# A change to a kernel

A Trainium2 kernel in raw Bass. Each change is traced through the code before it is run; then its result is given, and at the end why.

## The inputs

From the reference program:

~~~python
kernel_name = 'mk_flamingo_gated_d4_seqx_r8_5355d6'
~~~

The reference program's inputs, by name, type and shape:

~~~text
x: float32 [2, 256, 512]
ctx_4096: float32 [2, 512, 512]
g_xattn: float32 [4]
g_ffn: float32 [4]
L0_xattn_Wq: float32 [512, 4096]
L0_xattn_Wk: float32 [512, 512]
L0_xattn_Wv: float32 [512, 512]
L0_xattn_Wo: float32 [4096, 512]
L0_ffn_W_org: float32 [512, 512]
L0_ffn_lora_down: float32 [8, 512, 64]
L0_ffn_lora_up: float32 [8, 64, 512]
L0_ffn_lora_keys: float32 [8, 128]
L0_ffn_Wq: float32 [128, 512]
L1_xattn_Wq: float32 [1536, 512]
L1_xattn_Wk: float32 [384, 512]
L1_xattn_Wv: float32 [384, 512]
L1_xattn_Wo: float32 [512, 1536]
L1_ffn_route_w: float32 [8, 512]
L1_ffn_A: float32 [8, 16, 512]
L1_ffn_Bw: float32 [8, 512, 16]
L2_xattn_Wq: float32 [512, 512]
L2_xattn_Wk: float32 [512, 128]
L2_xattn_Wv: float32 [512, 128]
L2_xattn_Wo: float32 [512, 512]
L2_ffn_gate_w: float32 [1376, 512]
L2_ffn_up_w: float32 [1376, 512]
L2_ffn_down_w: float32 [512, 1376]
L2_ffn_gate_a: float32 [16, 512]
L2_ffn_gate_b: float32 [1376, 16]
L2_ffn_up_a: float32 [16, 512]
L2_ffn_up_b: float32 [1376, 16]
L2_ffn_down_a: float32 [16, 1376]
L2_ffn_down_b: float32 [512, 16]
L3_xattn_x1_scale: float32 [1]
L3_xattn_x1_zp: float32 [1]
L3_xattn_x2_scale: float32 [1]
L3_xattn_x2_zp: float32 [1]
L3_ffn_w_gate: float32 [1376, 512]
L3_ffn_w_up: float32 [1376, 512]
L3_ffn_w_down: float32 [512, 1376]
~~~

## The kernel

This version passes the check below. Parts that the changes do not touch are left out, as marked.

~~~python
from contextlib import ExitStack
import concourse.bass as bass
from concourse import mybir
ALU = mybir.AluOpType
ACT = mybir.ActivationFunctionType
AX = mybir.AxisListType
F32 = mybir.dt.float32
# ... lines 8 to 14 stand in the diff
KT = D // P
B = 2
ROWS = 512
RT = ROWS // P
CTX = 512
S = CTX + ROWS // B
VT = S // P
HI, LO = 0, 1
PAIRS = ((HI, HI), (HI, LO), (LO, HI))
FH = 1376
FT = -(-FH // P)
FPAD = FT * P
QCH = 3 * FT
MXB = 32
NQ = D // MXB
RNE = 1.5 * 2.0 ** 23
# ... lines 31 to 33 left out
class Count:
    def __init__(self, sem):
        self.sem, self.n, self.it, self.per = sem, 0, None, 0
    def enter(self, it, per):
        self.it, self.per, self.base, self.n = it, per, self.n, 0
    def leave(self, trips):
        assert self.n == self.per, (self.sem, self.n, self.per)
        self.n, self.it = self.base + trips * self.per, None
    def at(self, n):
        return n if self.it is None else self.it * self.per + (self.base + n)
    def inc(self, instruction):
        instruction.then_inc(self.sem, 1)
        self.n += 1
        return self.n
    def wait(self, engine, n=None):
        engine.wait_ge(self.sem, self.at(self.n if n is None else n))
class Attention:
    def __init__(self, tag, heads, kv, hd, tiles, first_tile, before):
        self.tag, self.heads, self.kv, self.hd = tag, heads, kv, hd
        self.g = heads // kv
        self.items = RT * heads
        self.pairs = self.items // 2
        self.scale = float(hd) ** -0.5
        inner, last = {}, {}
# ... lines 58 to 80 left out
        self.place = {j: i + 1 for i, j in enumerate(order)}
        assert len(self.place) == len(order) == 3 * kv + 3 * kv + heads + RT * heads
        self.bank = {j: 7 for j in order}
# ... lines 84 to 87 left out
        self.bank[self.tail[0]], self.bank[self.tail[1]] = 3, 6
# ... lines 89 to 112 left out
        self.before = before.after if before else dict.fromkeys(count, 0)
        self.after = {n: self.before[n] + count[n] for n in count}
A0 = Attention("l0", 32, 4, 128, (2, 5, 8, 11, 18, 21, 24, 27), 0, None)
A1 = Attention("l1", 16, 4, 96, (2, 5, 10), 8, A0)
def build(nc, t, out):
    with ExitStack() as ctx:
        sems = {}
        def sem(name):
            if name not in sems:
                sems[name] = ctx.enter_context(nc.semaphore(name))
            return sems[name]
        def sb(name, shape, dt=F32, scope=ctx):
            return scope.enter_context(nc.sbuf_tensor(name, shape, dt))
        ps = ctx.enter_context(nc.psum_tensor("ps", [P, 8, 512], F32))
        w3gu = nc.dram_tensor("w3gu", (2, FPAD, D), BF16, kind="Internal").ap()
        w3d = nc.dram_tensor("w3d", (D, FPAD), BF16, kind="Internal").ap()
        def bank(b, n=512, p=P):
            return ps[0:p, b, 0:n]
        ident = sb("ident", [P, P])
        x = sb("x", [P, RT, D])
        xT = sb("xT", [P, 2, KT, ROWS], F32R)
# ... lines 134 to 136 left out
        mv = sb("mv", [P, RT, 2])
        vare = sb("vare", [P, RT])
        rstd = sb("rstd", [P, RT])
        neghalf = sb("neghalf", [P, RT])
        one = sb("one", [P, 1])
        dve_seq = Count(sem("dve_seq"))
        rows_and_turned = sb("rows_and_turned", [P, 2, RT * D])
        xn = rows_and_turned[:, 0].rearrange("p (r n) -> p r n", r=RT)
        xTf = rows_and_turned[:, 1].rearrange("p (k n) -> p k n", k=KT)
        early = ExitStack()
        ctxT = sb("ctxT", [P, 2, KT, B * CTX], F32R, early)
        with ExitStack() as grp:
# ... lines 149 to 158 left out
            with ExitStack() as g2:
                vv0 = sb("vv0", [P, 2, B * VT, 2 * A0.hd], F32R, g2)
                worg = sb("worg", [P, KT, D], F32, g2)
                fwq = sb("fwq", [P, KT, P], F32, g2)
                w3a = sb("w3a", [P, 3 * D], F32, g2)
                fkeys = sb("fkeys", [P, 8], F32, g2)
# ... lines 165 to 177 left out
            w3scale = spare[:, 6 * D + 6 * NQ:6 * D + 6 * NQ + 3 * NQ // 2].bitcast(BF16)
# ... lines 179 to 192 stand in the diff
            coef = sb("coef", [B, 8], F32, grp)
# ... lines 194 to 200 stand in the diff
            wb = sb("wb", [P, D], F32, grp)
            top = sb("top", [P, RT, 1], F32, grp)
# ... lines 203 to 228 left out
        wdT = sb("wdT", [P, FT, D], BF16)
        identb = sb("identb", [P, P], BF16)
        amax = sb("amax", [P, 3, 64])
        minv = sb("minv", [P, 64])
        gate16 = sb("gate16", [P, 1])
# ... lines 234 to 246 stand in the diff
            fh = sb("fh", [P, D], F32, grp)
            f2gb3 = sb("f2gb3", [96, FT, 2, P], F32R, grp)
# ... lines 249 to 251 left out
            f2daT = sb("f2daT", [16, ROWS], F32, grp)
            zeros = sb("zeros", [P, D], F32R, grp)
# ... lines 254 to 260 stand in the diff
            h8 = sb("h8", [P, FPAD], F8, grp)
# ... lines 262 to 269 stand in the diff
            v.sem_inc(sem("layer_done"), 1)
        def add_to_x(r, b, gate, counter):
            nc.vector.scalar_tensor_tensor(x[:, r, :], bank(b), tg[:, gate:gate + 1], x[:, r, :],
                                           ALU.mult, ALU.add).then_inc(counter, 1)
# ... lines 274 to 281 left out
            nc.vector.tensor_scalar(vare[:], mv[:, :, 1], 1e-5, None, ALU.add).then_inc(sem("ln_var"), 1)
            v.wait_ge(sem("ln_rstd"), 1)
            for r in range(RT):
                nc.vector.tensor_scalar(xn[:, r, :], x[:, r, :], mv[:, r, 0:1], rstd[:, r:r + 1],
                                        ALU.subtract, ALU.mult).then_inc(sem("rows_ready"), 1)
        def ln_row(s, r):
            return 1 + RT * (s - 1) + r + 1
# ... lines 289 to 296 left out
            nc.vector.tensor_scalar(vare[:, r:r + 1], mv[:, r, 1:2], 1e-5, None, ALU.add).then_inc(sem("ln_var"), 1)
        def ln_row_out(v, s, r):
            v.wait_ge(sem("ln_rstd"), ln_row(s, r))
            nc.vector.tensor_scalar(xn[:, r, :], x[:, r, :], mv[:, r, 0:1], rstd[:, r:r + 1],
                                    ALU.subtract, ALU.mult).then_inc(sem("rows_ready"), 1)
# ... lines 302 to 308 left out
            g.wait_ge(sem("ln_var"), 1)
            g.wait_ge(sem("const"), 4)
            nc.gpsimd.tensor_tensor(rstd[:], vare[:], neghalf[:], ALU.pow).then_inc(sem("ln_rstd"), 1)
        def ln_pool(g, s):
            for r in range(RT):
                g.wait_ge(sem("ln_var"), ln_row(s, r))
                nc.gpsimd.tensor_tensor(rstd[:, r:r + 1], vare[:, r:r + 1], neghalf[:, r:r + 1],
                                        ALU.pow).then_inc(sem("ln_rstd"), 1)
# ... lines 317 to 321 left out
            pe.wait_ge(sem("rows_ready"), RT * u + r + 1)
# ... lines 323 to 328 left out
        def turn_between(pe, u, work):
            turn_row(pe, u, 0)
            for r in range(RT):
                if r + 1 < RT:
                    turn_row(pe, u, r + 1)
                pe.wait_ge(sem("xT_hi"), RT * u + r + 1)
                work(r)
        def turn_act(a, u, plain=False, which=range(RT)):
            for r in which:
                a.wait_ge(sem("turned"), RT * u + r + 1)
# ... lines 339 to 351 stand in the diff
        def per_block(ap):
            return ap.unsqueeze(2).to_broadcast([ap.shape[0], ap.shape[1], MXB])
        def att_wait(engine, A, name, n):
            if A.before[name] + n > 0:
                engine.wait_ge(sem(f"att_{name}"), A.before[name] + n)
        def att_sp(sp, A, u, between=None):
            def load_weights(n):
                if n in (0, A0.stored):
                    sp.wait_ge(sem("xT_hi"), RT * u + RT)
# ... lines 361 to 363 left out
            def store_weights(n):
                sp.wait_ge(sem("w3_done"), n * 4 + 4)
                gate_up = w3gu.rearrange("w (f p) n -> p f w n", p=P)
                down = w3d.rearrange("(k p) (f c) -> p f k c", p=P, c=P)
# ... lines 368 to 372 left out
            for j, entry in enumerate(A.stream):
# ... lines 374 to 395 left out
                else:
                    sp.dma_start(to[0:A.hd], t[f"{A.tag}_wo"][h]).then_inc(arrived, 16)
                if j == 2 and between:
                    between()
# ... lines 400 to 405 stand in the diff
                nc.gpsimd.tensor_tensor(w3turn[:], one[:], one[:], ALU.mult)
                nc.gpsimd.tensor_scalar(w3y[:], w3y[:], 6.0, -6.0, ALU.min, ALU.max).then_inc(sem("w3_done"), 1)
                g.wait_ge(sem("w3_done"), n * 4 + 1)
                nc.gpsimd.tensor_tensor(w3y[:], w3y[:], w3a[:], ALU.add).then_inc(sem("w3_done"), 1)
# ... lines 410 to 416 left out
            for j, entry in enumerate(A.stream):
                w, h, part = entry
                n = KT * A.hd
                if w == "k":
                    dst, src = wk[:, :, 0:n], raw[:, j % 2, 0:n]
                    att_wait(g, A, "w_full", A.place["K", h - 1, 1] if h else 0)
# ... lines 423 to 428 stand in the diff
                else:
                    dst, src = wo[0:A.hd, h % 2], raw[0:A.hd, j % 2, :]
                    att_wait(g, A, "w_full", A.place["O", h - 2, RT - 1] if h >= 2 else 0)
# ... lines 432 to 437 left out
                if entry in A.round_after:
                    round_weights(A.round_after[entry])
                if A is A1 and entry == ("o", 6, 0):
# ... lines 441 to 446 stand in the diff
            b, j = divmod(c, 3)
            return values_of[A][:, part, b * VT + 2 * j:b * VT + 2 * j + 2, :]
        def att_pe(pe, A, u):
            hd = A.hd
            vv = values_of[A]
            def wait(name, n):
                att_wait(pe, A, name, n)
# ... lines 454 to 552 left out
            pe.wait_ge(sem("xT_lo"), (u // 2 + 1) * RT)
# ... lines 554 to 582 left out
            def wait(name, n):
                att_wait(a, A, name, n)
# ... lines 585 to 624 left out
        def att_dve(v, A, gate):
            hd = A.hd
            def wait(name, n):
                att_wait(v, A, name, n)
# ... lines 629 to 709 left out
            for r in range(RT):
                what = ("O", A.heads - 1, r)
# ... lines 712 to 726 stand in the diff
                                    pattern=[[1, D]], channel_multiplier=-64).then_inc(sem("f0_member"), 1)
# ... lines 728 to 809 stand in the diff
                ln_row_dve(v, 2, r, sem("added"), 0 * RT + r + 1)
        def mlp1_sp(sp):
            att_wait(sp, A1, "w_full", A1.place["K", A1.kv - 1, 1])
# ... lines 813 to 864 left out
                add_to_x(r, 4 + r, 3, sem("added"))
                ln_row_dve(v, 4, r, sem("added"), 1 * RT + r + 1)
# ... lines 867 to 878 left out
            g.wait_ge(sem("layer_done"), 3)
# ... lines 880 to 923 left out
                pe.wait_ge(sem("xT_lo"), 2 * RT + r + 1)
# ... lines 925 to 1171 left out
            v.sem_inc(sem("rows_ready"), RT)
# ... lines 1173 to 1175 left out
                add_to_x(r, 4 + r, 4, sem("added"))
                ln_row_dve(v, 5, r, sem("added"), 2 * RT + r + 1)
        SHIFT = 6
        def mx_fp6(v, out, src, q8, slot, parts):
            nb = src.shape[1] // MXB
            peak = amax[:, slot]
            top = 7.5 * 2.0 ** -SHIFT
# ... lines 1183 to 1204 stand in the diff
# ... lines 1205 to 1212 left out
            sp.wait_ge(sem("layer_done"), 5)
# ... lines 1214 to 1245 left out
                f2_split_lo(g, "wd", n)
# ... lines 1247 to 1256 stand in the diff
                f2_split_lo(g, "wg", n)
                f2_split_lo(g, "wd", n)
        col_banks = (7, 4)
        def att3_columns_pe(pe, b):
# ... lines 1261 to 1268 stand in the diff
            pe.wait_ge(sem("xT_lo"), 4 * RT)
# ... lines 1270 to 1336 left out
            a.wait_ge(sem("layer_done"), 5)
            nc.scalar.activation(thrice(f2a[:, HI]), f2a_raw[:].unsqueeze(2).to_broadcast([P, KT, 3, 32]),
                                 ACT.Copy).then_inc(sem("f2_a_hi"), 1)
        def mlp2_loop_act(a):
            a.wait_ge(sem("f2_aT_full"), 1)
            nc.scalar.activation(f2aT[:], bank(7, 512, 96), ACT.Copy).then_inc(sem("f2_aT"), 1)
# ... lines 1343 to 1352 stand in the diff
                if j >= 2:
                    a.wait_ge(sem("f2_down"), j - 1)
                nc.scalar.activation(f2h[:, j % 2, HI], fh[:], ACT.Copy).then_inc(sem("f2_hi"), 1)
                if j + 2 < FT:
                    f2_split_hi(a, "wg", j + 2)
                if j + 1 < FT:
# ... lines 1359 to 1369 stand in the diff
            nc.vector.tensor_tensor(thrice(f2a[:, LO]), f2a_raw[:].unsqueeze(2).to_broadcast([P, KT, 3, 32]),
                                    thrice(f2a[:, HI]).bitcast(F32), ALU.subtract).then_inc(sem("f2_a_split"), 1)
        def consts3_dve(v):
            v.wait_ge(sem("l3_sz"), 16)
            two = sz[:].rearrange("p (a b) -> p a b", b=2)
            dve_seq.inc(nc.vector.reciprocal(inv[:], two[:, :, 0]))
            dve_seq.inc(nc.vector.tensor_scalar(zc[:, 0:2], two[:, :, 1], -1.0, 128.0, ALU.mult, ALU.add))
# ... lines 1377 to 1389 stand in the diff
                dve_seq.inc(nc.vector.tensor_scalar(ctxn[:], ctxn[:], inv[:, 1:2], sz[:, 3:4], ALU.mult, ALU.add))
# ... lines 1391 to 1397 left out
        def mlp2_dve(v):
# ... lines 1399 to 1401 left out
            for j in range(FT):
# ... lines 1403 to 1406 left out
                nc.vector.tensor_tensor(fh[:], bank(5), fe[:], ALU.mult).then_inc(sem("f2_h"), 1)
                v.wait_ge(sem("f2_hi"), j + 1)
                nc.vector.tensor_tensor(f2h[:, j % 2, LO], fh[:], f2h[:, j % 2, HI].bitcast(F32),
# ... lines 1410 to 1511 stand in the diff
                for k in range(KT):
# ... lines 1513 to 1515 left out
            def gate_up(r):
                pe.wait_ge(sem("m3_xT"), r + 1)
                for w in range(2):
# ... lines 1519 to 1527 stand in the diff
                            last = nc.tensor.matmul(flat(3 * w)[:, lo:hi], xqT[:, k, r * P:(r + 1) * P],
                                                    wguT[:, w, k, lo:hi], start=(k == 0), stop=(k == KT - 1))
# ... lines 1530 to 1552 stand in the diff
            gate_up(0)
# ... lines 1554 to 1560 left out
        def mlp3_act(a):
# ... lines 1562 to 1566 left out
            def exps(r):
                a.wait_ge(sem("m3_gate"), r + 1)
                if r:
# ... lines 1570 to 1585 stand in the diff
                    exps(r + 2)
        H_PARTS = [(0, 8 * P, "m3_hq"), (8 * P, FPAD, "m3_hq")]
# ... lines 1588 to 1594 stand in the diff
                v.wait_ge(sem("m3_up"), r + 1)
                nc.vector.scalar_tensor_tensor(mh[:], me[:], 16.0, flat(3), ALU.mult,
                                               ALU.mult).then_inc(sem("m3_h"), 1)
                v.wait_ge(sem("m3_h"), r + 1)
                if r >= 2:
                    v.wait_ge(sem("m3_hturned"), 2 * (r - 1))
# ... lines 1601 to 1612 stand in the diff
            hidden(1)
            add(0)
# ... lines 1615 to 1676 left out
        def _(a):
            for b in range(B):
                a.wait_ge(sem(f"ctx_loaded{b}"), 16)
                nc.scalar.activation(ctxT[:, HI, :, b * CTX:(b + 1) * CTX], ctxraw[:, :, b * CTX:(b + 1) * CTX],
                                     ACT.Copy).then_inc(sem("ctx_hi"), 1)
            a.wait_ge(sem("gates_loaded"), 16)
# ... lines 1683 to 1690 stand in the diff
            a.wait_ge(sem("w3_stored"), 32 * A1.stored)
            turn_act(a, 3, plain=True)
# ... lines 1693 to 1701 left out
            turn_act(a, 5, plain=True)
# ... lines 1703 to 1709 stand in the diff
            def split_context(b):
                cols = slice(b * CTX, (b + 1) * CTX)
# ... lines 1712 to 1803 left out
~~~

## The check

Each version is built for the chip and then run in the instruction-level simulator with its race detector on. The run must end, and the outputs must be finite and agree with the reference within bounds. A version can fail by a data race, a semaphore race, a deadlock, NaN or inf, wrong values, a read of memory that it has not written, or a refusal by the build. The simulator fills memory that was never written with NaN and refuses most reads of bytes that still belong to an earlier tile.

## Change 1, to the kernel above

~~~diff
--- before.py
+++ after.py
@@ -8,7 +8,6 @@
 F32R = mybir.dt.float32r
 BF16 = mybir.dt.bfloat16
 U32 = mybir.dt.uint32
-U16 = mybir.dt.uint16
 F8 = mybir.dt.float8e4
 P = 128
 D = 512
@@ -179,14 +178,22 @@
             w3o = spare[:, 6 * D + 8 * NQ:6 * D + 8 * NQ + 3 * D // 2].bitcast(BF16)
             small = spare[:, 6 * D + 8 * NQ + 3 * D // 2:]
             nmax, rsum, rden, w3turn = small[:, 0:32], small[:, 32:64], small[:, 64:96], small[:, 96:97]
+            with ExitStack() as g2:
+                sb("kept8", [P, 2, B * VT, 2 * A0.hd], F32, g2)
+                worg_lo = sb("worg_lo", [P, KT, D], F32R, g2)
             values_of = {A0: vv0, A1: vv1}
+        with ExitStack() as grp:
+            sb("kept7", [P, 4, 512], F32, grp)
+            worg_hi = sb("worg_hi", [P, KT, D], F32R, grp)
         with ExitStack() as grp:
             sb("kept0", [P, 12, 512], F32, grp)
             ctxraw = sb("ctxraw", [P, KT, B * CTX], F32, grp)
         with ExitStack() as grp:
-            sb("kept", [P, 12, 512], F32, grp)
+            sb("kept", [P, 16, 512], F32, grp)
             down = sb("down", [P, KT, D], F32, grp)
             up = sb("up", [P, KT, D], F32, grp)
+            downs = sb("downs", [P, 2, KT, D], F32R, grp)
+            ups = sb("ups", [P, 2, KT, D], F32R, grp)
             msum = sb("msum", [P, KT, B], F32, grp)
             qc = sb("qc", [P, B], F32, grp)
             soft = sb("soft", [B, 16], F32, grp)
@@ -194,7 +201,7 @@
             coefT = sb("coefT", [8, B], F32, grp)
             member = sb("member", [8, D], F32, grp)
             spread = sb("spread", [P, KT, B], F32, grp)
-            hT = sb("hT", [P, KT, ROWS], F32, grp)
+            hT = sb("hT", [P, 2, KT, ROWS], F32R, grp)
         with ExitStack() as grp:
             sb("kept1", [P, 2, 512], F32, grp)
             wa = sb("wa", [P, KT, 136], F32, grp)
@@ -234,13 +241,11 @@
         sz = sb("sz", [P, 4])
         inv = sb("inv", [P, 2])
         zc = sb("zc", [P, 4])
+        zs = sb("zs", [P, 4])
         q2b = sb("q2b", [P, 2 * KT, D], BF16)
         q1b = sb("q1b", [P, RT, D], BF16)
-        pick = sb("pick", [P, 66], BF16)
-        unshift = sb("unshift", [P, 1])
-        zrow = sb("zrow", [33, 2])
-        lnt = sb("lnt", [P, 3, 2 * RT])
-        peak2 = sb("peak2", [P, 3, 64, 2], BF16)
+        onesb = sb("onesb", [P, P], BF16)
+        rowc = sb("rowc", [P, RT])
         with ExitStack() as grp:
             ctxn = sb("ctxn", [P, 2 * KT, D], F32, grp)
             fe = sb("fe", [P, D], F32, grp)
@@ -254,7 +259,7 @@
             f2h = sb("f2h", [P, 2, 2, D], F32R, grp)
         with ExitStack() as grp:
             q1T = sb("q1T", [P, KT, ROWS], BF16, grp)
-            colz = sb("colz", [33, B, D], F32, grp)
+            colc = sb("colc", [P, B, D], F32, grp)
             xqT = sb("xqT", [P, KT, ROWS], BF16, grp)
             me = sb("me", [P, FPAD], F32, grp)
             mh = sb("mh", [P, FPAD], F32, grp)
@@ -262,8 +267,6 @@
             x8 = sb("x8", [P, D], F8, grp)
             hq = sb("hq", [P, 2, FPAD], BF16, grp)
             hqT = sb("hqT", [P, FT, P], BF16, grp)
-            rowz = sb("rowz", [33, RT, P], F32, grp)
-        act_seq = Count(sem("act_seq"))
         block = ctx.enter_context(nc.Block())
         def layer_done(v, counter, value):
             v.wait_ge(counter, value)
@@ -339,13 +342,13 @@
                 to = (xTf if plain else xT[:, HI])[:, :, r * P:(r + 1) * P]
                 nc.scalar.activation(to, bank(TURN_BANK.get(u, 0) + r).rearrange("p (k c) -> p k c", k=KT),
                                      ACT.Copy).then_inc(sem("xT_hi"), 1)
-        def turn_dve(v, u, which=range(RT)):
+        def turn_dve(v, u, which=range(RT), done="xT_lo"):
             for r in which:
                 v.wait_ge(sem("xT_hi"), RT * u + r + 1)
                 nc.vector.tensor_tensor(xT[:, LO, :, r * P:(r + 1) * P],
                                         bank(TURN_BANK.get(u, 0) + r).rearrange("p (k c) -> p k c", k=KT),
                                         xT[:, HI, :, r * P:(r + 1) * P].bitcast(F32),
-                                        ALU.subtract).then_inc(sem("xT_lo"), 1)
+                                        ALU.subtract).then_inc(sem(done), 1)
         EXP = 0x7F800000
         def blocks(ap):
             return ap.rearrange("p (b c) -> p b c", c=MXB)
@@ -400,6 +403,7 @@
             for entry, n in late:
                 if entry not in A.split:
                     store_weights(n)
+        base_after = {("o", h, 0): k for k, h in enumerate((22, 24, 25, 27))}
         def att_pool(g, A, layer_norm):
             def round_weights(n):
                 g.wait_ge(sem("w3_step"), n * 3 + 3)
@@ -423,6 +427,8 @@
                 elif w == "v":
                     dst, src = wv[:, :, part * n:(part + 1) * n], raw[:, j % 2, 0:n]
                     att_wait(g, A, "w_full", A.place["V", h - 2, 5] if h else 0)
+                    if A is A1 and h == 0 and part == 0:
+                        g.wait_ge(sem("f0_small"), 1)
                 elif w == "q":
                     dst, src = wq[:, h % 2, :, 0:n], raw[:, j % 2, 0:n]
                     att_wait(g, A, "w_full", A.place["Q", h - 2, 0] if h >= 2 else 0)
@@ -441,6 +447,16 @@
                     att2_split_pool(g, l2wkv, l2wkv_raw, "l2_wkv", 1)
                 if A is A1 and entry == ("o", 13, 0):
                     att2_split_pool(g, l2wq, l2wq_raw, "l2_wq", 2)
+                if A is A0 and entry in base_after:
+                    k = base_after[entry]
+                    if k == 0:
+                        att_wait(g, A, "w_full", A.place["V", 2, 5])
+                        g.wait_ge(sem("f0_worg"), 16)
+                    nc.gpsimd.tensor_tensor(worg_hi[:, k, :], worg[:, k, :], one[:].to_broadcast([P, D]),
+                                            ALU.mult).then_inc(sem("f0_worg_hi"), 1)
+                    g.wait_ge(sem("f0_worg_hi"), k + 1)
+                    nc.gpsimd.tensor_tensor(worg_lo[:, k, :], worg[:, k, :], worg_hi[:, k, :].bitcast(F32),
+                                            ALU.subtract).then_inc(sem("f0_worg_lo"), 1)
                 if j == 2:
                     layer_norm()
         def values_tile(A, part, pair, c):
@@ -712,15 +728,24 @@
                 if what in A.tail:
                     job(what)
                 ln_row_dve(v, s, r, sem("att_w"), A.before["w"] + A.place[what])
+                if A is A0 and r >= 2:
+                    turn_dve(v, 1, [r - 2], "f0_xT_lo")
         def mlp0_early_sp(sp):
             for dst, name in ((worg, "f0_worg"), (fwq, "f0_wq")):
                 sp.dma_start(dst[:], t[name].rearrange("(k p) n -> p k n", p=P)).then_inc(sem(name), 16)
             sp.dma_start(fkeys[:], t["f0_keys"]).then_inc(sem("f0_keys"), 16)
         def mlp0_sp(sp):
-            sp.wait_ge(sem("layer_done"), 1)
+            att_wait(sp, A0, "scores", A0.items)
             for dst, name in ((down, "f0_down"), (up, "f0_up")):
                 sp.dma_start(dst[:], t[name].rearrange("(k p) n -> p k n", p=P)).then_inc(sem(name), 16)
+        def mlp0_weight_lo(g, dst, raw_weights, name):
+            g.wait_ge(sem(f"{name}_hi"), 1)
+            nc.gpsimd.tensor_tensor(dst[:, LO].rearrange("p k n -> p (k n)"),
+                                    raw_weights[:].rearrange("p k n -> p (k n)"),
+                                    dst[:, HI].bitcast(F32).rearrange("p k n -> p (k n)"),
+                                    ALU.subtract).then_inc(sem(f"{name}_lo"), 1)
         def mlp0_pool(g):
+            mlp0_weight_lo(g, downs, down, "f0_down")
             nc.gpsimd.memset(member[:], 1.0).then_inc(sem("f0_member"), 1)
             g.wait_ge(sem("f0_member"), 1)
             nc.gpsimd.affine_select(out=member[:], in_=member[:], compare_op=ALU.is_ge, fill=0.0, base=0,
@@ -728,82 +753,105 @@
             g.wait_ge(sem("f0_member"), 2)
             nc.gpsimd.affine_select(out=member[:], in_=member[:], compare_op=ALU.is_ge, fill=0.0, base=63,
                                     pattern=[[-1, D]], channel_multiplier=64).then_inc(sem("f0_member"), 1)
+            mlp0_weight_lo(g, ups, up, "f0_up")
         def mlp0_pe(pe):
             def base(r):
+                pe.wait_ge(sem("f0_xT_lo"), r + 1)
                 for k in range(KT):
-                    nc.tensor.matmul(bank(4 + r), xTf[:, k, r * P:(r + 1) * P], worg[:, k, :],
-                                     start=(k == 0), stop=False)
+                    for xp, wp in PAIRS:
+                        nc.tensor.matmul(bank(4 + r), xT[:, xp, k, r * P:(r + 1) * P],
+                                         (worg_hi, worg_lo)[wp][:, k, :], start=(k == 0 and (xp, wp) == PAIRS[0]),
+                                         stop=False)
             def down_part(j):
                 if j == 3:
                     pe.wait_ge(sem("f0_spread"), 1)
                 for k in range(KT):
-                    last = nc.tensor.matmul(bank(j), down[:, k, j * P:(j + 1) * P], xTf[:, k, :],
-                                            start=(k == 0), stop=(k == KT - 1))
+                    for wp, xp in PAIRS:
+                        last = nc.tensor.matmul(bank(j), downs[:, wp, k, j * P:(j + 1) * P], xT[:, xp, k, :],
+                                                start=(k == 0 and (wp, xp) == PAIRS[0]),
+                                                stop=(k == KT - 1 and (wp, xp) == PAIRS[-1]))
                 last.then_inc(sem("f0_h"), 1)
-            def base_and_query(r):
-                if r == RT - 1:
-                    pe.wait_ge(sem("f0_msum"), 1)
-                    pe.wait_ge(sem("f0_wq"), 16)
-                    for k in range(KT):
-                        last = nc.tensor.matmul(bank(0, B), fwq[:, k, :], msum[:, k, :], start=(k == 0),
-                                                stop=(k == KT - 1))
-                    last.then_inc(sem("f0_small"), 1)
-                base(r)
-            pe.wait_ge(sem("f0_worg"), 16)
-            turn_between(pe, 1, base_and_query)
+            pe.wait_ge(sem("f0_worg_lo"), KT)
+            turn_between(pe, 1, base)
+            pe.wait_ge(sem("f0_msum"), B)
+            pe.wait_ge(sem("f0_wq"), 16)
+            for k in range(KT):
+                last = nc.tensor.matmul(bank(3, B), fwq[:, k, :], msum[:, k, :], start=(k == 0), stop=(k == KT - 1))
+            last.then_inc(sem("f0_small"), 1)
+            pe.wait_ge(sem("f0_down_lo"), 1)
+            down_part(0)
             pe.wait_ge(sem("f0_qc"), 1)
             pe.wait_ge(sem("f0_keys"), 16)
-            nc.tensor.matmul(bank(1, 8, B), qc[:], fkeys[:], start=True, stop=True).then_inc(sem("f0_small"), 1)
-            pe.wait_ge(sem("f0_down"), 16)
-            down_part(0)
+            nc.tensor.matmul(bank(2, 8, B), qc[:], fkeys[:], start=True, stop=True).then_inc(sem("f0_small"), 1)
+            down_part(1)
             pe.wait_ge(sem("f0_coef"), 1)
-            nc.tensor.transpose(bank(2, B, 8), coef[:], ident[0:B, 0:B]).then_inc(sem("f0_small"), 1)
-            down_part(1)
+            nc.tensor.transpose(bank(3, B, 8), coef[:], ident[0:B, 0:B]).then_inc(sem("f0_small"), 1)
+            down_part(2)
             pe.wait_ge(sem("f0_coefT"), 1)
             pe.wait_ge(sem("f0_member"), 3)
             for k in range(KT):
                 last = nc.tensor.matmul(ps[:, 3, k * B:(k + 1) * B], member[:, k * P:(k + 1) * P], coefT[:],
                                         start=True, stop=True)
             last.then_inc(sem("f0_small"), 1)
-            down_part(2)
             down_part(3)
-            pe.wait_ge(sem("f0_up"), 16)
+            pe.wait_ge(sem("f0_up_lo"), 1)
             for r in range(RT):
                 for k in range(KT):
                     if r == 0 or r == 2:
                         pe.wait_ge(sem("f0_hT"), (k * B + r // 2) + 1)
-                    last = nc.tensor.matmul(bank(4 + r), hT[:, k, r * P:(r + 1) * P], up[:, k, :],
-                                            start=False, stop=(k == KT - 1))
+                    for hp, wp in PAIRS:
+                        last = nc.tensor.matmul(bank(4 + r), hT[:, hp, k, r * P:(r + 1) * P], ups[:, wp, k, :],
+                                                start=False, stop=(k == KT - 1 and (hp, wp) == PAIRS[-1]))
                 last.then_inc(sem("f0_out"), 1)
+        def mlp0_early_act(a):
+            att_wait(a, A0, "pv", A0.pairs)
+            for dst, raw_weights, name in ((downs, down, "f0_down"), (ups, up, "f0_up")):
+                a.wait_ge(sem(name), 16)
+                nc.scalar.activation(dst[:, HI].rearrange("p k n -> p (k n)"),
+                                     raw_weights[:].rearrange("p k n -> p (k n)"),
+                                     ACT.Copy).then_inc(sem(f"{name}_hi"), 1)
         def mlp0_act(a):
             a.wait_ge(sem("f0_small"), 1)
-            nc.scalar.activation(qc[:], bank(0, B), ACT.Copy,
+            nc.scalar.activation(qc[:], bank(3, B), ACT.Copy,
                                  scale=1.0 / (ROWS // B) * float(P) ** -0.5).then_inc(sem("f0_qc"), 1)
             a.wait_ge(sem("f0_nmax"), 1)
-            nc.scalar.activation(soft[:, 0:8], bank(1, 8, B), ACT.Exp, bias=soft[:, 8:9],
+            nc.scalar.activation(soft[:, 0:8], bank(2, 8, B), ACT.Exp, bias=soft[:, 8:9],
                                  accum_out=soft[:, 9:10]).then_inc(sem("f0_exp"), 1)
+            a.wait_ge(sem("f0_spread"), 1)
+            for k in range(KT):
+                a.wait_ge(sem("f0_h"), k + 1)
+                for b in range(B):
+                    nc.scalar.activation(hT[:, HI, k, b * 256:(b + 1) * 256], ps[:, k, b * 256:(b + 1) * 256],
+                                         ACT.Copy, scale=spread[:, k, b:b + 1]).then_inc(sem("f0_hT_hi"), 1)
         def mlp0_dve(v):
-            v.wait_ge(sem("xT_hi"), RT * 2)
-            nc.vector.tensor_reduce(msum[:], xTf[:].rearrange("p k (b n) -> p k b n", b=B), AX.X,
-                                    ALU.add).then_inc(sem("f0_msum"), 1)
+            for b in range(B):
+                if b == 0:
+                    turn_dve(v, 1, [2], "f0_xT_lo")
+                else:
+                    turn_dve(v, 1, [3], "f0_xT_lo")
+                v.wait_ge(sem("f0_xT_lo"), 2 * b + 2)
+                nc.vector.tensor_reduce(msum[:, :, b], xT[:, :, :, b * 256:(b + 1) * 256].bitcast(F32).rearrange(
+                    "p s k n -> p k s n"), AX.XY, ALU.add).then_inc(sem("f0_msum"), 1)
             v.wait_ge(sem("f0_small"), 2)
-            nc.vector.tensor_reduce(soft[:, 8:9], bank(1, 8, B), AX.X, ALU.max,
+            nc.vector.tensor_reduce(soft[:, 8:9], bank(2, 8, B), AX.X, ALU.max,
                                     negate=True).then_inc(sem("f0_nmax"), 1)
             v.wait_ge(sem("f0_exp"), 1)
             dve_seq.inc(nc.vector.reciprocal(soft[:, 10:11], soft[:, 9:10]))
             dve_seq.wait(v)
             nc.vector.tensor_scalar(coef[:], soft[:, 0:8], soft[:, 10:11], None, ALU.mult).then_inc(sem("f0_coef"), 1)
             v.wait_ge(sem("f0_small"), 3)
-            nc.vector.tensor_copy(coefT[:], bank(2, B, 8)).then_inc(sem("f0_coefT"), 1)
+            nc.vector.tensor_copy(coefT[:], bank(3, B, 8)).then_inc(sem("f0_coefT"), 1)
             v.wait_ge(sem("f0_small"), 4)
             nc.vector.tensor_copy(spread[:], bank(3, KT * B).rearrange("p (k b) -> p k b", k=KT)).then_inc(
                 sem("f0_spread"), 1)
             v.wait_ge(sem("f0_spread"), 1)
             for k in range(KT):
-                v.wait_ge(sem("f0_h"), k + 1)
+                v.wait_ge(sem("f0_hT_hi"), B * (k + 1))
                 for b in range(B):
-                    nc.vector.tensor_scalar(hT[:, k, b * 256:(b + 1) * 256], ps[:, k, b * 256:(b + 1) * 256],
-                                            spread[:, k, b:b + 1], None, ALU.mult).then_inc(sem("f0_hT"), 1)
+                    cols = slice(b * 256, (b + 1) * 256)
+                    nc.vector.scalar_tensor_tensor(hT[:, LO, k, cols], ps[:, k, cols], spread[:, k, b:b + 1],
+                                                   hT[:, HI, k, cols].bitcast(F32), ALU.mult,
+                                                   ALU.subtract).then_inc(sem("f0_hT"), 1)
             for r in range(RT):
                 v.wait_ge(sem("f0_out"), r + 1)
                 add_to_x(r, 4 + r, 1, sem("added"))
@@ -1183,22 +1231,18 @@
             def step(ins):
                 dve_seq.inc(ins)
                 dve_seq.wait(v)
-            def pairs(ap):
-                return ap.rearrange("p (b i j) -> p b i j", i=MXB // 2, j=2)
             step(nc.vector.tensor_reduce(peak[:, 0:nb], blocks(src), AX.X, ALU.max, apply_absolute_value=True))
             step(nc.vector.tensor_scalar(peak[:, 0:nb], peak[:, 0:nb], 2.0 ** -100, None, ALU.max))
             dve_seq.inc(nc.vector.tensor_scalar(minv[:, 0:nb].bitcast(U32), peak[:, 0:nb].bitcast(U32), EXP, EXP,
                                                 ALU.bitwise_and, ALU.bitwise_xor))
-            high = peak[:, 0:nb].bitcast(U16).rearrange("p (b h) -> p b h", h=2)[:, :, 1:2].to_broadcast([P, nb, 2])
-            step(nc.vector.tensor_scalar(peak2[:, slot, 0:nb, :].bitcast(U16), high, EXP >> 16, None,
+            step(nc.vector.tensor_scalar(peak[:, 0:nb].bitcast(U32), peak[:, 0:nb].bitcast(U32), EXP, None,
                                          ALU.bitwise_and))
             for lo, hi, ready in parts:
                 b = slice(lo // MXB, hi // MXB)
-                scale = peak2[:, slot, b, :].unsqueeze(2).to_broadcast([P, (hi - lo) // MXB, MXB // 2, 2])
                 step(nc.vector.scalar_tensor_tensor(blocks(q8[:, lo:hi]), blocks(src[:, lo:hi]), 2.0 ** (1 - SHIFT),
                                                     per_block(minv[:, b]), ALU.mult, ALU.mult, saturate=False))
-                step(nc.vector.tensor_scalar(out[:, lo:hi], q8[:, lo:hi], top, -top, ALU.min, ALU.max))
-                nc.vector.tensor_tensor(pairs(out[:, lo:hi]), pairs(out[:, lo:hi]), scale,
+                step(nc.vector.tensor_scalar(q8[:, lo:hi], q8[:, lo:hi], top, -top, ALU.min, ALU.max, saturate=False))
+                nc.vector.tensor_tensor(blocks(out[:, lo:hi]), blocks(q8[:, lo:hi]), per_block(peak[:, b]),
                                         ALU.mult).then_inc(sem(ready), 1)
         W_COLS = {"wg": (0, 2 * D), "wd": (2 * D, 3 * D + 16)}
         def mlp2_early_sp(sp):
@@ -1247,10 +1291,8 @@
         def mlp2_pool(g):
             g.wait_ge(sem("layer_done"), 5)
             nc.gpsimd.memset(identb[:], 0.0).then_inc(sem("constb"), 1)
-            nc.gpsimd.memset(pick[:], 0.0).then_inc(sem("constb"), 1)
-            nc.gpsimd.memset(unshift[:], -(RNE + 128.0)).then_inc(sem("constb"), 1)
-            g.wait_ge(sem("constb"), 3)
-            nc.gpsimd.memset(pick[:, 32:33], 1.0).then_inc(sem("constb"), 1)
+            nc.gpsimd.memset(onesb[:], 1.0).then_inc(sem("constb"), 1)
+            g.wait_ge(sem("constb"), 2)
             nc.gpsimd.affine_select(out=identb[:], in_=identb[:], compare_op=ALU.not_equal, fill=1.0, base=0,
                                     pattern=[[-1, P]], channel_multiplier=1).then_inc(sem("constb"), 1)
             for n in range(2, FT):
@@ -1261,8 +1303,8 @@
             pe.wait_ge(sem("l3_qctx"), 1)
             pe.wait_ge(sem("f2_aT"), 1)
             for k in range(KT):
-                last = nc.tensor.matmul(bank(col_banks[b], 512, 33), pick[:, 32:65], q2b[:, KT * b + k, :],
-                                        start=(k == 0), stop=(k == KT - 1))
+                last = nc.tensor.matmul(bank(col_banks[b]), onesb[:], q2b[:, KT * b + k, :], start=(k == 0),
+                                        stop=(k == KT - 1))
             last.then_inc(sem("l3_col"), 1)
         def mlp2_pe(pe):
             pe.wait_ge(sem("f2_a_split"), 1)
@@ -1343,10 +1385,6 @@
             def exps(j):
                 a.wait_ge(sem("f2_gate"), j + 1)
                 nc.scalar.activation(fe[:], bank(4), ACT.Silu).then_inc(sem("f2_e"), 1)
-            def column_sums(b):
-                a.wait_ge(sem("l3_col"), b + 1)
-                nc.scalar.activation(colz[:, b, :], bank(col_banks[b], 512, 33), ACT.Identity,
-                                     bias=zrow[:, 1:2]).then_inc(sem("l3_colz"), 1)
             exps(0)
             for j in range(FT):
                 a.wait_ge(sem("f2_h"), j + 1)
@@ -1359,11 +1397,8 @@
                     exps(j + 1)
                 if j + 2 < FT:
                     f2_split_hi(a, "wd", j + 2)
-            a.wait_ge(sem("l3_consts"), 1)
-            column_sums(0)
             a.wait_ge(sem("f2_down"), FT)
             nc.scalar.activation(f2daT[:], bank(6, 512, 16), ACT.Copy).then_inc(sem("f2_daT"), 1)
-            column_sums(1)
         def mlp2_split_dve(v):
             v.wait_ge(sem("f2_a_hi"), 1)
             nc.vector.memset(zeros[:].bitcast(F32), 0.0)
@@ -1377,13 +1412,10 @@
             dve_seq.inc(nc.vector.tensor_tensor(zc[:, 2:3], sz[:, 0:1], sz[:, 2:3], ALU.mult))
             dve_seq.wait(v)
             dve_seq.inc(nc.vector.tensor_tensor(zc[:, 2:3], zc[:, 2:3], tg[:, 6:7], ALU.mult))
-            dve_seq.inc(nc.vector.memset(zrow[:], 0.0))
+            dve_seq.inc(nc.vector.tensor_scalar(zc[:, 3:4], zc[:, 0:1], zc[:, 1:2], float(D), ALU.mult, ALU.mult))
             dve_seq.wait(v)
-            dve_seq.inc(nc.vector.tensor_scalar(zrow[0:1, 0:1], zc[0:1, 0:1], 1.0, None, ALU.mult))
-            dve_seq.inc(nc.vector.tensor_scalar(zrow[32:33, 0:1], zc[32:33, 0:1], float(D), None, ALU.mult))
-            dve_seq.inc(nc.vector.tensor_scalar(zrow[32:33, 1:2], zc[32:33, 1:2], 1.0, None, ALU.mult))
+            dve_seq.inc(nc.vector.tensor_scalar(zs[:], zc[:], zc[:, 2:3], None, ALU.mult))
             dve_seq.wait(v)
-            v.sem_inc(sem("l3_consts"), 1)
         def quantise_context(v, stage):
             if stage == 0:
                 v.wait_ge(sem("l3_ctx"), 16)
@@ -1410,102 +1442,73 @@
                                         ALU.subtract).then_inc(sem("f2_lo"), 1)
                 if 2 <= j < 5:
                     quantise_context(v, j - 2)
-            def added(r):
+            for b in range(B):
+                v.wait_ge(sem("l3_col"), b + 1)
+                nc.vector.tensor_scalar(colc[:, b, :], bank(col_banks[b]), zs[:, 0:1], None,
+                                        ALU.mult).then_inc(sem("l3_colc"), 1)
+            def quantise_row(r):
+                ln_row_out(v, 6, r)
+                v.wait_ge(sem("rows_ready"), RT * 7 + r + 1)
+                dve_seq.inc(nc.vector.tensor_scalar(xn[:, r, :], xn[:, r, :], inv[:, 0:1], sz[:, 1:2],
+                                                    ALU.mult, ALU.add))
+                dve_seq.wait(v)
+                dve_seq.inc(nc.vector.tensor_scalar(xn[:, r, :], xn[:, r, :], 0.0, 255.0, ALU.max, ALU.min))
+                dve_seq.wait(v)
+                nc.vector.tensor_scalar(q1b[:, r, :], xn[:, r, :], RNE, RNE + 128.0, ALU.add,
+                                        ALU.subtract).then_inc(sem("l3_q1"), 1)
+            for r in range(RT):
                 v.wait_ge(sem("f2_out"), r + 1)
                 add_to_x(r, r, 5, sem("added"))
-            def variance(r):
                 ln_row_variance(v, 6, r, sem("added"), 3 * RT + r + 1)
-            def clamp(r):
-                v.wait_ge(sem("l3_y"), r + 1)
-                nc.vector.tensor_scalar(xn[:, r, :], xn[:, r, :], 255.0, RNE, ALU.min,
-                                        ALU.add).then_inc(sem("l3_q1"), 1)
-            added(0)
-            variance(0)
-            added(1)
-            variance(1)
-            added(2)
-            clamp(0)
-            variance(2)
-            clamp(1)
-            added(3)
-            variance(3)
-            clamp(2)
-            att3_out_dve(v, 0)
-            clamp(3)
+                if r:
+                    quantise_row(r - 1)
+            quantise_row(RT - 1)
         out_banks = (6, 7, 4, 5)
+        def row_sum(r, n=1):
+            return ps[:, r, 256:256 + n]
         def att3_pe(pe):
             def turn(r):
                 pe.wait_ge(sem("l3_q1"), r + 1)
                 for k in range(KT):
-                    last = nc.tensor.transpose(bank(r)[:, k * P:(k + 1) * P], xn[:, r, k * P:(k + 1) * P], ident[:])
+                    last = nc.tensor.transpose(bank(r, 256).bitcast(BF16)[:, k * P:(k + 1) * P],
+                                               q1b[:, r, k * P:(k + 1) * P], identb[:])
                 last.then_inc(sem("b_turned"), 1)
             def product(r):
                 pe.wait_ge(sem("b_T"), r + 1)
                 for k in range(KT):
-                    last = nc.tensor.matmul(bank(r, P, 33), pick[:, 0:33], q1T[:, k, r * P:(r + 1) * P],
+                    last = nc.tensor.matmul(row_sum(r, 2), q1T[:, k, r * P:(r + 1) * P], onesb[:, 0:2],
                                             start=(k == 0), stop=(k == KT - 1))
                 last.then_inc(sem("l3_sum"), 1)
-                pe.wait_ge(sem("l3_colz"), 1 + r // 2)
+                if r < 3:
+                    pe.wait_ge(sem("l3_colc"), min(r, 2))
                 for k in range(KT):
-                    nc.tensor.matmul(bank(out_banks[r]), q1T[:, k, r * P:(r + 1) * P],
-                                     q2b[:, KT * (r // 2) + k, :], start=(k == 0), stop=False)
-            def zero_points(r):
-                pe.wait_ge(sem("l3_rowz"), r + 1)
-                nc.tensor.matmul(bank(out_banks[r]), rowz[:, r, :], colz[:, r // 2, :], start=False,
-                                 stop=True).then_inc(sem("l3_out"), 1)
+                    last = nc.tensor.matmul(bank(out_banks[r]), q1T[:, k, r * P:(r + 1) * P],
+                                            q2b[:, KT * (r // 2) + k, :], start=(k == 0), stop=(k == KT - 1))
+                last.then_inc(sem("l3_out"), 1)
             turn(0)
             for r in range(RT):
                 if r + 1 < RT:
                     turn(r + 1)
                 product(r)
-                zero_points(r)
-        def ln_small_act(a, s, r):
-            at_ = (s - 6) * RT + r
-            a.wait_ge(sem("ln_var"), ln_row(s, r))
-            act_seq.inc(nc.scalar.activation(lnt[:, 0, at_:at_ + 1], mv[:, r, 0:1], ACT.Copy, scale=-1.0))
-            a.wait_ge(sem("ln_rstd"), ln_row(s, r))
-            return [lnt[:, n, at_:at_ + 1] for n in range(3)]
-        def att3_row_act(a, r):
-            minus_mean, scale, shift = ln_small_act(a, 6, r)
-            act_seq.inc(nc.scalar.activation(scale, rstd[:, r:r + 1], ACT.Copy, scale=inv[:, 0:1]))
-            act_seq.wait(a)
-            act_seq.inc(nc.scalar.activation(shift, minus_mean, ACT.Identity, scale=scale, bias=sz[:, 1:2]))
-            act_seq.wait(a)
-            nc.scalar.activation(xn[:, r, :], x[:, r, :], ACT.Relu, scale=scale, bias=shift).then_inc(sem("l3_y"), 1)
-        def att3_turned_act(a, r):
+        def turn_b_act(a, r):
             a.wait_ge(sem("b_turned"), r + 1)
-            nc.scalar.activation(q1T[:, :, r * P:(r + 1) * P], bank(r).rearrange("p (k c) -> p k c", k=KT),
-                                 ACT.Identity, bias=unshift[:]).then_inc(sem("b_T"), 1)
-            a.wait_ge(sem("l3_sum"), r + 1)
-            nc.scalar.activation(rowz[:, r, :], bank(r, P, 33), ACT.Identity,
-                                 bias=zrow[:, 0:1]).then_inc(sem("l3_rowz"), 1)
-        def norm3_row_act(a, r):
-            minus_mean, scale, shift = ln_small_act(a, 7, r)
-            act_seq.wait(a)
-            act_seq.inc(nc.scalar.activation(shift, minus_mean, ACT.Copy, scale=rstd[:, r:r + 1]))
-            act_seq.wait(a)
-            nc.scalar.activation(xn[:, r, :], x[:, r, :], ACT.Identity, scale=rstd[:, r:r + 1],
-                                 bias=shift).then_inc(sem("l3_xn"), 1)
-        def att3_act(a):
-            att3_row_act(a, 0)
-            att3_row_act(a, 1)
-            att3_turned_act(a, 0)
-            att3_row_act(a, 2)
-            att3_turned_act(a, 1)
-            att3_row_act(a, 3)
-            att3_turned_act(a, 2)
-            norm3_row_act(a, 0)
-            att3_turned_act(a, 3)
-            norm3_row_act(a, 1)
-        def att3_out_dve(v, r):
+            nc.scalar.activation(q1T[:, :, r * P:(r + 1) * P],
+                                 bank(r, 256).bitcast(BF16).rearrange("p (k c) -> p k c", k=KT),
+                                 ACT.Copy).then_inc(sem("b_T"), 1)
+        def att3_dve_row(v, r):
+            v.wait_ge(sem("l3_sum"), r + 1)
+            nc.vector.tensor_scalar(rowc[:, r:r + 1], row_sum(r), zs[:, 1:2], zs[:, 3:4], ALU.mult,
+                                    ALU.add).then_inc(sem("l3_rowc"), 1)
+            v.wait_ge(sem("l3_rowc"), r + 1)
+            dve_seq.inc(nc.vector.scalar_tensor_tensor(x[:, r, :], colc[:, r // 2, :], rowc[:, r:r + 1], x[:, r, :],
+                                                       ALU.add, ALU.add))
             v.wait_ge(sem("l3_out"), r + 1)
+            dve_seq.wait(v)
             nc.vector.scalar_tensor_tensor(x[:, r, :], bank(out_banks[r]), zc[:, 2:3], x[:, r, :], ALU.mult,
                                            ALU.add).then_inc(sem("l3_added"), 1)
             ln_row_variance(v, 7, r, sem("l3_added"), r + 1)
         def flat(b, n=FPAD):
             return ps[:, b:b + 3, :].rearrange("p a c -> p (a c)")[:, 0:n]
-        def down_banks(r):
-            return (7, 7) if r < RT - 1 else (1, 0)
         def mlp3_pe(pe):
             def turn(r):
                 pe.wait_ge(sem("m3_xq"), r + 1)
@@ -1519,9 +1522,7 @@
                     if r:
                         pe.wait_ge(sem(("m3_e", "m3_h")[w]), r)
                     else:
-                        pe.wait_ge(sem("l3_rowz"), RT - 1 + w)
-                        if w:
-                            pe.wait_ge(sem("l3_added"), RT)
+                        pe.wait_ge(sem(("l3_rowc", "l3_added")[w]), (3, RT)[w])
                     for lo in range(0, FPAD, 512):
                         hi = min(lo + 512, FPAD)
                         for k in range(KT):
@@ -1530,23 +1531,18 @@
                     last.then_inc(sem(("m3_gate", "m3_up")[w]), 1)
             def down(r):
                 pe.wait_ge(sem("m3_hq"), r + 1)
-                if 0 < r < RT - 1:
+                if r:
                     pe.wait_ge(sem("m3_added"), r)
-                second, result = down_banks(r)
                 for j in range(FT):
                     if j == 8 and r == RT - 1:
                         pe.wait_ge(sem("m3_hq"), RT + 1)
-                    last = nc.tensor.transpose(bank((6, second)[j // 8]).bitcast(BF16)[:, (j % 8) * P:(j % 8 + 1) * P],
+                    last = nc.tensor.transpose(ps[:, 6 + j // 8, :].bitcast(BF16)[:, (j % 8) * P:(j % 8 + 1) * P],
                                                hq[:, r % 2, j * P:(j + 1) * P], identb[:])
                     if j == 7 or j == FT - 1:
                         last.then_inc(sem("m3_hturned"), 1)
-                if r < RT - 1:
-                    pe.wait_ge(sem("m3_hT"), 2 * r + 2)
+                pe.wait_ge(sem("m3_hT"), 2 * r + 2)
                 for j in range(FT):
-                    if r == RT - 1 and j in (0, 8):
-                        pe.wait_ge(sem("m3_hT"), 2 * r + 1 + j // 8)
-                    last = nc.tensor.matmul(bank(result), hqT[:, j, :], wdT[:, j, :], start=(j == 0),
-                                            stop=(j == FT - 1))
+                    last = nc.tensor.matmul(bank(7), hqT[:, j, :], wdT[:, j, :], start=(j == 0), stop=(j == FT - 1))
                 last.then_inc(sem("m3_out"), 1)
             pe.wait_ge(sem("m3_wT"), 3 * 16)
             turn(0)
@@ -1570,16 +1566,14 @@
                     a.wait_ge(sem("m3_h"), r)
                 nc.scalar.activation(me[:], flat(0), ACT.Silu, scale=16.0).then_inc(sem("m3_e"), 1)
             turned(0)
-            norm3_row_act(a, 2)
             exps(0)
-            norm3_row_act(a, 3)
             turned(1)
             exps(1)
             for r in range(RT):
-                for n, lo, hi in ((0, 0, 8), (1, 8, FT)):
-                    a.wait_ge(sem("m3_hturned"), 2 * r + n + 1)
+                for b, lo, hi in ((6, 0, 8), (7, 8, FT)):
+                    a.wait_ge(sem("m3_hturned"), 2 * r + b - 5)
                     nc.scalar.activation(hqT[:, lo:hi, :].rearrange("p j c -> p (j c)"),
-                                         bank((6, down_banks(r)[0])[n]).bitcast(BF16)[:, 0:(hi - lo) * P],
+                                         ps[:, b, :].bitcast(BF16)[:, 0:(hi - lo) * P],
                                          ACT.Copy).then_inc(sem("m3_hT"), 1)
                 if r + 2 < RT:
                     turned(r + 2)
@@ -1588,7 +1582,7 @@
         def layer3_dve(v):
             dve_seq.inc(nc.vector.tensor_scalar(gate16[:], tg[:, 7:8], 16.0, None, ALU.mult))
             def quantise_row(r):
-                v.wait_ge(sem("l3_xn"), r + 1)
+                v.wait_ge(sem("rows_ready"), RT * 8 + r + 1)
                 mx_fp6(v, q1b[:, r, :], xn[:, r, :], x8[:], 2, [(0, D, "m3_xq")])
             def hidden(r):
                 v.wait_ge(sem("m3_e"), r + 1)
@@ -1601,12 +1595,17 @@
                 mx_fp6(v, hq[:, r % 2], mh[:], h8[:], r % 2, H_PARTS if r == RT - 1 else [(0, FPAD, "m3_hq")])
             def add(r):
                 v.wait_ge(sem("m3_out"), r + 1)
-                nc.vector.scalar_tensor_tensor(x[:, r, :], bank(down_banks(r)[1]), gate16[:], x[:, r, :], ALU.mult,
+                nc.vector.scalar_tensor_tensor(x[:, r, :], bank(7), gate16[:], x[:, r, :], ALU.mult,
                                                ALU.add).then_inc(sem("m3_added"), 1)
-            att3_out_dve(v, 1)
+            att3_dve_row(v, 0)
+            att3_dve_row(v, 1)
+            ln_row_out(v, 7, 0)
             quantise_row(0)
-            att3_out_dve(v, 2)
-            att3_out_dve(v, 3)
+            att3_dve_row(v, 2)
+            ln_row_out(v, 7, 1)
+            att3_dve_row(v, 3)
+            ln_row_out(v, 7, 2)
+            ln_row_out(v, 7, 3)
             quantise_row(1)
             hidden(0)
             quantise_row(2)
@@ -1683,8 +1682,9 @@
             nc.scalar.activation(tg[:], gates[:], ACT.Tanh).then_inc(sem("gates_ready"), 1)
             turn_act(a, 0)
             att_act(a, A0, 0)
+            mlp0_early_act(a)
             a.wait_ge(sem("w3_stored"), 32 * A0.stored)
-            turn_act(a, 1, plain=True)
+            turn_act(a, 1)
             mlp0_act(a)
             turn_act(a, 2)
             att_act(a, A1, 2)
@@ -1703,7 +1703,8 @@
             mlp2_act(a)
             turn_act(a, 6)
             mlp2_loop_act(a)
-            att3_act(a)
+            for r in range(RT):
+                turn_b_act(a, r)
             mlp3_act(a)
         @block.vector
         def _(v):
~~~

### Trace

1. The hunks, in order:
   - The U16 name goes.
   - `kept8`/`worg_lo` and `kept7`/`worg_hi` appear; `kept` grows to 16x512; `downs`, `ups` and a split `hT` appear.
   - `zs`, `onesb`, `rowc` and `colc` replace `pick`, `unshift`, `zrow`, `lnt`, `peak2`, `colz`, `rowz` and `act_seq`.
   - `turn_dve` gets a `done` name.
   - The Pool splits worg after ("o", 22/24/25/27, 0), and A1's first v write waits on `f0_small`.
   - `att_dve` turns rows 0 and 1 early for A0.
   - mlp0 is rewritten with F32R pairs, in banks 0 to 7.
   - `mx_fp6` clamps in q8.
   - `constb` totals 3 instead of 5.
   - Layer 3 moves to `colc`/`rowc` on DVE with bf16 turns; its norms return to `rows_ready`.
   - The last row's down product moves to bank 7.
   - The ACT block calls change to match.

2. Space. The mlp0 group holds 32 KiB kept, 8+8 for `down`/`up`, 16+16 for `downs`/`ups`, 16 for `hT`, 2 for `member`, and less than 1 more: about 99 KiB. The printed persistent tensors live there (ident 0.5, x 8, xT 16, rows_and_turned 16, ctxT 32) add 72.5. The sum is about 171 of 208 KiB, with a few tensors unprinted. No overflow follows.

3. Who owns the bytes of `worg_hi`? It starts 8 KiB into the group and is 8 KiB long. Its first write waits on `A.place["V", 2, 5]`, the last use of A0's value weights (v is indexed in pairs, h = 0, 2). The next writer, A1's ("v", 0, 0), waits `f0_small >= 1`. That increment sits on a PE matmul after all four `base(r)`, and matmuls complete in order. So both ends are guarded if the region is `wv`. The declaration is left out, but the waits fit it. `kept8` has exactly the size of `vv0` (24576 bytes), so `worg_lo` would sit on `worg`. An in-place subtraction of row k, after `worg_hi[k]` has completed by `f0_worg_hi >= k+1`, is elementwise and sound.

4. Can that new Pool wait close a cycle? `f0_small` 1 needs PE's `base(0..3)`, hence `rows_ready` 5..8, hence `ln_rstd` for s=1. A1's `layer_norm` at j == 2 serves its own input norm, s=2 (`ln_row_dve(v, 2, ...)` follows mlp0). s=1 belongs before A1's weights on the Pool. `mlp0_pool` waits `f0_down_hi`, which ACT gives in `mlp0_early_act` after `pv` and the load. Neither needs s=1. No cycle is visible.

5. DVE now waits inside the O tail. At r=2 it waits `xT_hi >= 5`. ACT gives that after `mlp0_early_act`, `w3_stored` and `turned` 5; PE gives `turned` after `rows_ready` 5 and `f0_worg_lo >= 4`. Does any of these need DVE past r=2? The loads wait on `scores`, and `worg_lo` comes from the Pool stream up to ("o", 27, 0). PE must finish O for r=3; the tail uses banks 3 and 6. The w3 steps are in left-out jobs, and the printed tail only runs `job(what)` for tail items. The chain closes on the printed lines. At r=3 DVE turns row 1, and `mlp0_dve` turns rows 2 and 3.

6. `msum`: b=0 waits `f0_xT_lo >= 2`, b=1 waits 4. Columns 0:256 are rows 0 and 1, both halves. The view p k s n reduced over XY gives [P, KT], matching `msum[:, :, b]`. PE waits `f0_msum >= 2`. The separate semaphore leaves the `xT_lo` counts 4 and 8 in `att_pe` untouched.

7. Banks of mlp0.
   - The query product goes to bank 3 after `f0_msum` 2, so the turn reads of row 3 are over. `down_part(0)` writes bank 0, already read.
   - Keys go to bank 2 after `f0_qc`; `down_part(1)` uses bank 1.
   - After `f0_coef`, the transpose goes to bank 3 (ACT read it before `f0_qc`). `down_part(2)` goes to bank 2, read by nmax and exp before coef.
   - DVE reads bank 3 while PE is in bank 2. The member products wait `f0_coefT`, and `down_part(3)` waits `f0_spread`.
   - For each k, ACT reads bank k twice, then DVE waits `f0_hT_hi >= 2(k+1)`, so they do not meet in one bank. The Trainium skill's PSUM page makes any two engines in one bank and quadrant an error; the waits keep them apart.

8. `base` leaves banks 4..7 open (stop=False) and the up product adds with start=False. No other group starts there between, so the has_written bits hold. `f0_hT` waits are k*2+1 at r=0 and k*2+2 at r=2, against two increments per k. Right.

9. May `down`, `up`, `downs` and `ups` land early? `kept` rose from 24 to 32 KiB, protecting the front buffers, and the loads wait all `scores`, the ACT copies all `pv`. What lies at 32 to 80 KiB is in left-out lines. This is the least visible place; no printed line shows a conflict.

10. `constb`: two memsets, a wait for 2, then affine makes 3. A printed waiter for 5 would hang, but the only printed waiter is the Pool itself. `att3_columns_pe` waits `l3_qctx` and `f2_aT`, not `constb`, in both versions. No stale count appears.

11. Constants. `zs = zc * zc2`; `zc3 = zc0*zc1*512`. Then `colc = colsum*zs0` and `rowc = rowsum*zs1 + zs3`, plus `product*zc2`: the full expansion of (q1+z0)(q2+z1) scaled. Each step is separated by `dve_seq.wait`. `colc` takes the 4 KiB that `colz` had, over `ctxn`, whose last reader is DVE itself, at j=4.

12. Layer 3 counts. s=6 rows end at `RT*7+r+1`: six earlier norms give 24, and the extra `v.sem_inc(sem("rows_ready"), RT)` gives 28. s=7 gives `RT*8+r+1`. Both agree.

13. Layer 3 banks.
   - `turn(r)` writes bytes 0:1024 of bank r after `l3_q1`, which follows `add_to_x` out of bank r. The row sum uses column 256 after `b_T`.
   - `product(0)` waits `l3_colc >= 0` on bank 6, whose `f2daT` read precedes `turn_b_act` on ACT. r=1 waits 1 (bank 7), r=2 waits 2 (bank 4), and r=3 (bank 5) follows.
   - Gate banks 0..2 wait `l3_rowc >= 3`; up banks 3..5 wait `l3_added >= 4`. DVE reaches both without gate output.
   - `q1b[:, 0]` is overwritten after `l3_out` 1, past its turn.

14. Down. `2*r + b - 5` gives 2r+1 and 2r+2. r=3 waits `m3_added >= 3` before bank 7, then `m3_hT >= 8`. The split `m3_hq` gives 4 and 5. Right.

15. `mx_fp6`: the AND overwrites `peak` right after the `minv` read with no wait between. Is that a race? It is write-after-read on one engine, and the PSUM page calls VectorE strict FIFO; the VectorE page warns of read-after-write only, and says the next op starts when the pipe has emptied; whether the detector accepts the pair on these grounds is left open. `minv` is read after a wait on the later count. The result clips in fp8 with saturate off, and 7.5*2^-6 is exact there. Values hold.

16. Weighing. No certain fault was found. The riskiest new access is the early write of `downs` and `ups` under attention, guarded by `att_wait(a, A0, "pv", A0.pairs)`; the `f0_xT_lo` turn inside the O tail comes next, closed by `mlp0_early_act` depending on nothing in that tail. The forecast is a pass, with the unseen layout as the remaining doubt.

Verdict before the run: it passes the check (chance of passing: 80 in 100).

### Result

The version passed the check. It also gave the right result on a Trainium2 chip.

## Why change 1 passed

A near version failed with a data race:

~~~text
PsumBankConflict: PSUM bank conflict (core 0): Activation READ(ps) and the earlier PE WRITE(ps) both use PSUM bank 0, partitions 0-31, and nothing orders them: the earlier instruction is PE instruction #3984 and engine Activation is only synchronized with PE instructions through #3972.
Prior Instruction I-6283 :  PE Matmult out=[dt.float32@ps_set:[[4096, 128], [1, 512]]] in=[dt.float32r@xT_set+1536:[[4096, 128], [1, 512]], dt.float32r@downs_set+3584:[[4096, 128], [1, 128]]] start_tensor_calc=False stop_tensor_calc=True tile_size=(128, 128) tile_position=(0, 0)  update:S[f0_h]++1
[cut]
~~~

From that version to this one:

~~~diff
--- before.py
+++ after.py
@@ -777,5 +777,5 @@
             pe.wait_ge(sem("f0_wq"), 16)
             for k in range(KT):
-                last = nc.tensor.matmul(bank(0, B), fwq[:, k, :], msum[:, k, :], start=(k == 0), stop=(k == KT - 1))
+                last = nc.tensor.matmul(bank(3, B), fwq[:, k, :], msum[:, k, :], start=(k == 0), stop=(k == KT - 1))
             last.then_inc(sem("f0_small"), 1)
             pe.wait_ge(sem("f0_down_lo"), 1)
@@ -783,8 +783,8 @@
             pe.wait_ge(sem("f0_qc"), 1)
             pe.wait_ge(sem("f0_keys"), 16)
-            nc.tensor.matmul(bank(1, 8, B), qc[:], fkeys[:], start=True, stop=True).then_inc(sem("f0_small"), 1)
+            nc.tensor.matmul(bank(2, 8, B), qc[:], fkeys[:], start=True, stop=True).then_inc(sem("f0_small"), 1)
             down_part(1)
             pe.wait_ge(sem("f0_coef"), 1)
-            nc.tensor.transpose(bank(2, B, 8), coef[:], ident[0:B, 0:B]).then_inc(sem("f0_small"), 1)
+            nc.tensor.transpose(bank(3, B, 8), coef[:], ident[0:B, 0:B]).then_inc(sem("f0_small"), 1)
             down_part(2)
             pe.wait_ge(sem("f0_coefT"), 1)
@@ -813,8 +813,8 @@
         def mlp0_act(a):
             a.wait_ge(sem("f0_small"), 1)
-            nc.scalar.activation(qc[:], bank(0, B), ACT.Copy,
+            nc.scalar.activation(qc[:], bank(3, B), ACT.Copy,
                                  scale=1.0 / (ROWS // B) * float(P) ** -0.5).then_inc(sem("f0_qc"), 1)
             a.wait_ge(sem("f0_nmax"), 1)
-            nc.scalar.activation(soft[:, 0:8], bank(1, 8, B), ACT.Exp, bias=soft[:, 8:9],
+            nc.scalar.activation(soft[:, 0:8], bank(2, 8, B), ACT.Exp, bias=soft[:, 8:9],
                                  accum_out=soft[:, 9:10]).then_inc(sem("f0_exp"), 1)
             a.wait_ge(sem("f0_spread"), 1)
@@ -834,5 +834,5 @@
                     "p s k n -> p k s n"), AX.XY, ALU.add).then_inc(sem("f0_msum"), 1)
             v.wait_ge(sem("f0_small"), 2)
-            nc.vector.tensor_reduce(soft[:, 8:9], bank(1, 8, B), AX.X, ALU.max,
+            nc.vector.tensor_reduce(soft[:, 8:9], bank(2, 8, B), AX.X, ALU.max,
                                     negate=True).then_inc(sem("f0_nmax"), 1)
             v.wait_ge(sem("f0_exp"), 1)
@@ -841,5 +841,5 @@
             nc.vector.tensor_scalar(coef[:], soft[:, 0:8], soft[:, 10:11], None, ALU.mult).then_inc(sem("f0_coef"), 1)
             v.wait_ge(sem("f0_small"), 3)
-            nc.vector.tensor_copy(coefT[:], bank(2, B, 8)).then_inc(sem("f0_coefT"), 1)
+            nc.vector.tensor_copy(coefT[:], bank(3, B, 8)).then_inc(sem("f0_coefT"), 1)
             v.wait_ge(sem("f0_small"), 4)
             nc.vector.tensor_copy(spread[:], bank(3, KT * B).rearrange("p (k b) -> p k b", k=KT)).then_inc(
~~~

The fragile place is the small products woven between the four `down_part` calls. The near version put the query product in bank 0. PE then ran `down_part(0)`, which writes bank 0, after waiting only for `f0_down_lo`; `pe.wait_ge(sem("f0_qc"), 1)` comes after it. ACT's read of `bank(0, B)` for `qc` was therefore ordered behind the query product alone.

The message fits. PE #3984 increments `f0_h` and reads `downs_set+3584` (LO, k=3, j=0), the last of the 12 matmuls of `down_part(0)`. #3972, 12 earlier, is the last query matmul. The reader is not printed, but is very likely the `qc` activation.

The same shape stood in bank 1 (keys, then `down_part(1)`) and bank 2 (transpose, then `down_part(2)`); neither was reported.

Now each of the three moved products (query, keys, transpose) sits in a bank that the following `down_part` leaves alone. Query and transpose use bank 3, keys bank 2. Bank 3 is rewritten after `f0_coef`, which follows `f0_qc`. `down_part(2)` follows `f0_coef`, so the `nmax` and exp reads are over. `down_part(3)` waits for `f0_spread`.

The deciding rule is in the message and in the Trainium skill's PSUM page: two engines must not use one bank and quadrant unordered.

The trace in hindsight. The forecast was right. Step 7 decided it: it follows each small product's bank, its readers and the next PE write, and closes exactly what the near version broke.

One paraphrase is false. Step 15: "says the next op starts when the pipe has emptied". The VectorE page adds that a next op that is not held starts earlier. So that reason does not order the `minv` read before the overwrite of `peak`; the right result on the chip is the evidence.

Steps 3, 4, 5, 9 and 10 rested partly on left-out lines: the place of `worg_hi`, the Pool's s=1 norm, the O tail, the bytes under `downs` and `ups`, and the waiters of `constb`. The pass found no fault there.

To carry over. When small PSUM products are interleaved with large ones on PE, check for each bank that PE waits on the readers' semaphore before its next write to that bank, not merely somewhere later.
